# A change to a kernel

A Trainium2 kernel in raw Bass. Each change is traced through the code before it is run; then its result is given, and at the end why.

## The inputs

From the reference program:

~~~python
kernel_name = 'mk_xattn_ffn_d1_seqx_r2_837a37'
~~~

The reference program's inputs, by name, type and shape:

~~~text
x: float32 [4, 1024, 1024]
ctx_1024: float32 [4, 1024, 512]
L0_xattn_in_proj_w: float32 [1024, 512]
L0_xattn_conv_w: float32 [1024, 4]
L0_xattn_conv_b: float32 [1024]
L0_xattn_x_proj_w: float32 [64, 1024]
L0_xattn_dt_proj_w: float32 [1024, 32]
L0_xattn_dt_proj_b: float32 [1024]
L0_xattn_A_log: float32 [1024, 16]
L0_xattn_D: float32 [1024]
L0_ffn_switch_w: float32 [8, 1048576]
L0_ffn_switch_b: float32 [8]
L0_ffn_w1: float32 [8, 64, 64]
L0_ffn_b1: float32 [8, 64]
L0_ffn_w2: float32 [8, 64, 64]
L0_ffn_b2: float32 [8, 64]
L0_ffn_w3: float32 [1024, 1024]
L0_ffn_b3: float32 [1024]
~~~

## The kernel

This version passes the check below. Parts that the changes do not touch are left out, as marked.

~~~python
from contextlib import ExitStack
import concourse.bass as bass
from concourse import mybir
F32 = mybir.dt.float32
U32 = mybir.dt.uint32
ALU = mybir.AluOpType
ACT = mybir.ActivationFunctionType
AX = mybir.AxisListType
P = 128
NB, L, DI, DM = 4, 1024, 1024, 512
T = 512
TH = L // T
TB = T // P
J = DI // P
N = 16
DR = 32
DC = 4
E = 8
HD = 64
DK = DM // P
EPS = 1e-5
PAIRS = N // 2
CH = T + DC - 1
SD = 128
QD = 128
NQ = DI // QD
B3 = 64
RA = 4
RH = 3
SLOTS = PAIRS
STEPS = TH * J
AHEAD = 10
UR = 2 * J
S, F0, F1, F2 = 0, 1, 2, 3
class Plan:
    def __init__(self, scan, old):
        self.scan, self.old = scan, old
        self.slots = [[] for _ in range(STEPS * SLOTS)]
        rows = []
        if scan:
            for st in range(STEPS):
                t = SLOTS * st
                self.add(t + 1, "v", st)
                if st % J == J - 2:
                    self.add(t + 3, "x_proj", st // J)
                self.add(t + 4, "in_proj", st)
                self.add(t + 6, "zT", st)
            for k in range(J):
                rows.append((37 + 4 * k, "ln1", k))
                self.add(40 + 4 * k, "ln1_stats", k)
            self.add(124, "ln1_rstd")
            self.add(126, "ln1_shift")
        if old:
            for k in range(TB):
                self.logits(TB + k, 4 + 5 * k, 3, rows, F0 + k % 2)
            self.add(30, "logit_sum")
            self.add(31, "route")
            for u, turned, hidden, tiles in (
                (0, [32, 34, 37, 39], 41, [59 + 9 * i // 4 for i in range(NQ)]),
                (1, [78, 80, 83, 85], 87, [105 + 9 * i // 4 for i in range(NQ)]),
            ):
                for k in range(TB):
                    rows.append((turned[k] - 4, "turn", u, k))
                    self.add(turned[k] - 1, "renorm", u, k)
                    self.add(turned[k], "turn", u, k)
                    self.add(turned[k] + 2, "turned", u, k)
                for hp in range(J):
                    self.add(hidden + 2 * hp + 2, "expert_out", u, hp)
                    self.add(hidden + 2 * hp + 4, "out_add", u, hp)
                for hp in range(J):
                    self.add(hidden + 2 * hp, "hidden", u, hp)
                    self.add(hidden + 2 * hp + 2, "gelu", u, hp)
                for i in range(NQ):
                    self.add(tiles[i - 1] if i else hidden, "w3_load", u, i)
                    self.add(tiles[i], "res_load", u, i)
                    self.add(tiles[i], "tile", u, i)
                    self.add(tiles[i] + 3, "tile_out", u, i)
        if scan:
            for k in range(TB):
                self.logits(k, 99 + 5 * k, 3, rows, F2)
        self.row = {}
        for i, (t, *what) in enumerate(sorted(rows, key=lambda r: r[0])):
            self.row[tuple(what)] = i
            self.slots[t].insert(0, ("row_load", *what))
        self.rows = len(rows)
        self.use, self.uses = {}, [0, 0, 0, 0]
        for slot in self.slots:
            for what, *args in slot:
                for name, bank in self.banks(what, args):
                    self.use[name] = (bank, self.uses[bank])
                    self.uses[bank] += 1
    def add(self, t, *what):
        self.slots[t].append(what)
    def logits(self, k, t, span, rows, bank):
        rows.append((t, "logits", k))
        self.add(t + 3, "stats", k)
        self.add(t + 3, "rstd", k)
        self.add(t + 5, "shift", k)
        self.add(t + 6, "norm", k)
        loads = DI // SD
        for i in range(loads):
            at = t + 6 + i * span // loads
            self.add(at - 2, "sw_load", k, i)
            self.add(at, "logit", k, i, bank)
        self.add(t + 7 + span, "diagonal", k)
    @staticmethod
    def banks(what, args):
        if what in ("in_proj", "x_proj", "zT", "v"):
            return [((what, *args), S)]
        if what == "logit" and args[1] == 0:
            return [(("logit", args[0]), args[2])]
        if what == "logit_sum":
            return [(("logit_sum",), F2)]
        if what in ("turn", "hidden"):
            return [((what, *args, 0), F0), ((what, *args, 1), F1)]
        if what == "expert_out":
            return [((what, *args), F2)]
        if what == "tile":
            return [((what, *args), F0 + args[1] % 2)]
        return []
FIRST, NEXT, LAST = Plan(True, False), Plan(True, True), Plan(False, True)
LEAD_USES = (AHEAD // 2 + 2, AHEAD // 2, 0, 0)
def build(nc, x, ctxT, w_inT, conv_w, conv_b, x_projT, dt_projT, dt_b, A_log, D, sw, sw_b,
          w1T, b1, w2T, b2, w3T, b3, out):
    x1_d = nc.dram_tensor("x1_scratch", (NB, L, DI), F32, kind="Internal").ap()
    bc_d = nc.dram_tensor("bc_scratch", (NB * TH + 1, 2 * N, T), F32, kind="Internal").ap()
    with ExitStack() as ctx:
        def sb(name, shape, dt=F32):
            return ctx.enter_context(nc.sbuf_tensor(name, shape, dt))
        counts = []
        def sem(name, start=0):
            s = ctx.enter_context(nc.semaphore(name))
            counts.append((s, 1 + start))
            return s
        ident = sb("ident", [P, P])
        ones = sb("ones", [P, P])
        diag = sb("diag", [P, 32])
        iota = sb("iota", [P, E])
        half = sb("half", [P, 1])
        xpw = sb("xpw", [P, J, DR + 2 * N])
        dtw = sb("dtw", [B3 + 1, DI])
        cw = sb("cw", [P, J, DC])
        cb = sb("cb", [P, J])
        Dv = sb("Dv", [P, J])
        Av = sb("Av", [P, J * N])
        b1c = sb("b1c", [P, E])
        b2c = sb("b2c", [P, E])
        swb = sb("swb", [P, E])
        ctxs = sb("ctxs", [P, DK, T])
        win = sb("win", [P, 2, DK, P])
        xpad = sb("xpad", [P, CH])
        halo = sb("halo", [P, J, DC - 1])
        cacc = sb("cacc", [P, T])
        u = sb("u", [P, UR, T])
        dtaug = sb("dtaug", [DR + 1, TH, T])
        Bb = sb("Bb", [P, N, T])
        Cb = sb("Cb", [P, N, T])
        du = sb("du", [P, T])
        delta = sb("delta", [P, 2, T])
        dA = sb("dA", [P, RA, T])
        h = sb("h", [P, 2 * RH, T])
        state = sb("state", [P, J * N])
        Dd = sb("Dd", [P, P])
        xz = sb("xz", [P, T])
        szT = sb("szT", [P, TB, P])
        xt = sb("xt", [P, TB, P])
        mv1 = sb("mv1", [P, J, 2])
        r1 = sb("r1", [P, J])
# ... lines 169 to 171 left out
        mv = sb("mv", [P, 2])
        r2 = sb("r2", [P, 2 * TB])
        nm2 = sb("nm2", [P, 2 * TB])
        sww = sb("sww", [P, 2, E, SD])
        lgm = sb("lgm", [P, E, 32])
        lgr = sb("lgr", [P, 2 * TB, E])
        rt = sb("rt", [P, 7, E])
        idx = sb("idx", [P, E], U32)
# ... lines 180 to 183 left out
        b2s = sb("b2s", [P, 1])
        xT = sb("xT", [P, J, T])
        hs = sb("hs", [P, 2, T])
        w3q = sb("w3q", [P, 2, J, QD])
        res = sb("res", [P, 2, TB, QD])
        bcs = cacc[DR:DR + 2 * N, :]
        w12 = hs[:].rearrange("p i (e f) -> p i e f", e=E)
        wt = sww[:, 0].rearrange("p e s -> p (e s)")[:, 0:E * HD].rearrange("p (e f) -> p e f", e=E)
        duB = ctx.enter_context(nc.psum_tensor("duB", [P, 3, T], F32))
        yT = ctx.enter_context(nc.psum_tensor("yT", [P, TB, P], F32))
        dense = ctx.enter_context(nc.psum_tensor("dense", [P, 4, T], F32))
# ... lines 195 to 204 left out
        experts_loaded = sem("experts_loaded")
        w3_loaded = [sem(f"w3_loaded{p}") for p in (0, 1)]
        res_loaded = [sem(f"res_loaded{p}") for p in (0, 1)]
        out_stored = [sem(f"out_stored{p}") for p in (0, 1)]
# ... lines 209 to 212 left out
        evac = [sem(f"evac{s}") for s in range(4)]
# ... lines 214 to 250 left out
        o_done = sem("o_done")
        w3_done = sem("w3_done", start=1)
        settled = sem("settled")
        CONSTS = 13
        MASKS = 3
# ... lines 256 to 259 left out
        def settle(eng):
            eng.sem_inc(settled, 1)
        def turns(eng, slot):
            for t in range(STEPS * SLOTS):
                slot(0, FIRST, t)
            with eng.Fori(1, NB) as b:
                for t in range(STEPS * SLOTS):
                    slot(b, NEXT, t)
            for t in range(STEPS * SLOTS):
                slot(NB, LAST, t)
        def count(plan, b, name):
            bank, at = plan.use[name]
            if plan is FIRST:
                return LEAD_USES[bank] + at
            return NEXT.uses[bank] * (b - 1) + (LEAD_USES[bank] + FIRST.uses[bank] + at)
        def filled_last_step(plan, b, st, what):
            if st:
                return count(plan, b, (what, st - 1)) + 1
            return NEXT.uses[S] * (b - 1) + (LEAD_USES[S] + FIRST.use[(what, STEPS - 1)][1] + 1)
        def bank_of(plan, name):
            return plan.use[name][0]
        def row_at(plan, b, what):
            i = plan.row[what]
            if plan is FIRST:
                return i % 2, J // 2 + i // 2
            return i % 2, NEXT.rows // 2 * (b - 1) + (J // 2 + FIRST.rows // 2 + i // 2)
        def late(plan, t, q):
            return t % SLOTS == q and (t >= SLOTS or plan is not FIRST) and (plan.scan or t < SLOTS)
        def chunk_block(G):
            return G // STEPS, G // J % TH, G % J
        def wrap(b):
            return b % NB
        def f_index(b, k):
            return 2 * TB * b + k
        def logit_batch(b, k):
            return b - 1 if k >= TB else b
        @block.sync
        def _(sync):
            e = sync
            def load_row(p, src):
                e.dma_start(row[:, p, :], src.rearrange("o p d -> p (o d)")).then_inc(row_loaded[p], 16)
            def load_win(G, j):
                e.dma_start(win[:, G % 2], w_inT[:, j * P:(j + 1) * P].rearrange("(k p) e -> p k e", p=P)) \
                    .then_inc(win_loaded[G % 2], 16)
            def load_ctx(b, th):
                e.dma_start(ctxs[:], ctxT[bass.ds(b, 1), :, th * T:(th + 1) * T]
                            .rearrange("o (k p) t -> p (o k) t", p=P)).then_inc(ctx_loaded, 16)
            def load_bc(c, q):
                for i, dst in ((0, Bb), (N, Cb)):
                    e.dma_start(dst[:, 2 * q:2 * q + 2, :], bc_d[bass.ds(c, 1), i + 2 * q:i + 2 * q + 2, :]
                                .rearrange("o n t -> (o n) t").partition_broadcast(P)).then_inc(bc_loaded[q], 16)
            def load_xz(b, th, j):
                e.dma_start(xz[:], x[bass.ds(b, 1), j * P:(j + 1) * P, th * T:(th + 1) * T]
                            .rearrange("o e t -> (o e) t")).then_inc(xz_loaded, 16)
# ... lines 314 to 316 left out
            with nc.allow_non_contiguous_dma(reason="small weights, once"):
                for dst, src in (
# ... lines 319 to 327 left out
                    (swb[:], sw_b.partition_broadcast(P)),
                    (dtw[B3:B3 + 1], b3.rearrange("(o d) -> o d", o=1)),
                    (dtw[0:DR], dt_projT),
                    (dtw[DR:DR + 1], dt_b),
                ):
                    e.dma_start(dst, src).then_inc(const_loaded, 16)
            for G in range(2, AHEAD + 1):
                if G <= J and G >= 1:
                    k = G - 2
                    if k >= 2:
# ... lines 338 to 353 left out
            def reload_bc(g, c, q):
                if q == 0:
                    e.wait_ge(bc_stored, 1 + 16 * (c + 1))
                    settle(e)
                e.wait_ge(duB_done, 1 + N * g + 2 * q + 2)
                settle(e)
                e.wait_ge(prod_done, 1 + 1 + PAIRS * g + q + 1)
                settle(e)
                load_bc(c, q)
            def slot(b, plan, t):
# ... lines 364 to 371 left out
                if plan.scan:
                    th, j = divmod(st, J)
                    if q == 5:
                        e.wait_ge(xin_done, 1 + g + AHEAD + 1)
                        settle(e)
                        load_win(st + AHEAD + 1, (st + AHEAD + 1) % J)
                    if q == 6 and j == J - 3:
                        e.wait_ge(xin_done, 1 + g + AHEAD + 2)
                        settle(e)
                        load_ctx(wrap(b + 1), th)
                    if q == 6 and j == J - 2:
                        e.wait_ge(evac[S], 1 + count(plan, b, ("x_proj", th)) + 1)
                        settle(e)
                        e.dma_start(bc_d[bass.ds(c + 1, 1)].rearrange("o n t -> (o n) t"), bcs) \
                            .then_inc(bc_stored, 16)
                    if j == J - 1 and q >= 2:
                        reload_bc(g, c + 1, q - 2)
                    if j == 0 and q < 2 and late(plan, t, q):
                        reload_bc(g - 1, c, PAIRS - 2 + q)
                    if q == 6:
# ... lines 392 to 395 left out
                    if q == 7:
                        e.wait_ge(zT_done, 1 + g + 1)
                        settle(e)
                        bo, th2, j2 = chunk_block(st + 1)
                        load_xz(wrap(b + 1) if bo else b, th2, j2)
                for what, *a in plan.slots[t]:
                    if what == "row_load":
                        p, filled = row_at(plan, b, tuple(a))
                        e.wait_ge(row_free[p], 1 + filled)
                        settle(e)
                        if a[0] == "ln1":
                            load_row(p, x[bass.ds(wrap(b + 1), 1), a[1] * P:(a[1] + 1) * P, :])
                        elif a[0] == "logits":
                            k = a[1]
                            e.wait_ge(x1_stored, 1 + 16 * (STEPS * b if k >= TB else STEPS * b + J))
                            settle(e)
                            load_row(p, x1_d[bass.ds(logit_batch(b, k), 1), k * P:(k + 1) * P, :])
                        else:
                            k = TB * a[1] + a[2]
                            settle(e)
                            load_row(p, x1_d[bass.ds(b - 1, 1), k * P:(k + 1) * P, :])
                    elif what == "sw_load":
                        k, i = a
                        if k == 0 and i == 0 and plan.old:
                            e.wait_ge(sel_step, 1 + 9 * b)
                            settle(e)
                        e.wait_ge(sw_used, 1 + (DI // SD) * f_index(logit_batch(b, k), k) + i)
                        settle(e)
                        e.dma_start(sww[:, i % 2], sw[:, k * P:(k + 1) * P, i * SD:(i + 1) * SD]
                                    .rearrange("e p d -> p e d")).then_inc(sww_loaded[i % 2], 16)
                    elif what == "logit_sum":
                        e.wait_ge(o_done, 1 + 2 * J * (b - 1))
                        settle(e)
                        for i, w in ((0, w1T), (1, w2T)):
                            for lo in (0, HD):
                                e.dma_start(w12[lo:lo + HD, i], w.rearrange("e r c -> r e c")) \
                                    .then_inc(experts_loaded, 16)
                    elif what == "w3_load":
                        uu, i = a
                        n = 2 * NQ * (b - 1) + NQ * uu + i
                        e.wait_ge(w3_done, 1 + n)
                        settle(e)
                        e.dma_start(w3q[:, i % 2], w3T[:, i * QD:(i + 1) * QD].rearrange("(k p) e -> p k e", p=P)) \
                            .then_inc(w3_loaded[i % 2], 16)
                    elif what == "res_load":
                        uu, i = a
                        e.wait_ge(out_stored[i % 2], 1 + 16 * (NQ * (b - 1) + NQ // 2 * uu + i // 2))
                        settle(e)
                        e.dma_start(res[:, i % 2], x1_d[bass.ds(b - 1, 1), uu * T:(uu + 1) * T, i * QD:(i + 1) * QD]
                                    .rearrange("o (k p) d -> p (o k) d", p=P)).then_inc(res_loaded[i % 2], 16)
                    elif what == "tile_out":
                        uu, i = a
                        e.wait_ge(evac[bank_of(plan, ("tile", uu, i))], 1 + count(plan, b, ("tile", uu, i)) + 1)
                        settle(e)
                        e.dma_start(out[bass.ds(b - 1, 1), uu * T:(uu + 1) * T, i * QD:(i + 1) * QD]
                                    .rearrange("o (k p) d -> p (o k) d", p=P), res[:, i % 2]) \
                            .then_inc(out_stored[i % 2], 16)
            turns(e, slot)
            for p in (0, 1):
                e.wait_ge(out_stored[p], 1 + 16 * NQ * NB)
        @block.gpsimd
        def _(pool):
# ... lines 458 to 463 left out
            def ln1_rstd(b):
                e.wait_ge(ln1_step, 1 + 3 * J * (b + 1))
                e.wait_ge(zn_done, 1 + STEPS * b)
                e.tensor_tensor(r1[:], mv1[:, :, 1], half[:, 0:1].broadcast_to([P, J]), ALU.pow).then_inc(ln1_rs, 1)
            ln1_rstd(0)
            def slot(b, plan, t):
# ... lines 470 to 490 left out
                for what, *a in plan.slots[t]:
                    if what == "rstd":
                        k = a[0]
                        f = f_index(logit_batch(b, k), k)
# ... lines 495 to 500 left out
        def _(pe):
            e = pe
            def in_proj(loads, par, bank, wait):
                e.wait_ge(win_loaded[par], 1 + 16 * loads)
                e.wait_ge(evac[bank], 1 + wait)
                for k in range(DK):
                    mm = e.matmul(dense[:, bank, :], win[:, par, k, :], ctxs[:, k, :],
                                  start=(k == 0), stop=(k == DK - 1))
                mm.then_inc(xin_done, 1)
            def x_proj(c, th, wait):
                e.wait_ge(u_done, 1 + J * (c + 1))
                e.wait_ge(evac[S], 1 + wait)
                for k in range(J):
                    mm = e.matmul(dense[0:DR + 2 * N, S, :], xpw[:, k, :], u[:, J * th + k, :],
                                  start=(k == 0), stop=(k == J - 1))
                mm.then_inc(xdbl_done, 1)
            def before_softplus(c, th, j, wait):
                e.wait_ge(dtrows_done, 1 + c + 1)
                e.wait_ge(evac[S], 1 + wait)
                e.matmul(dense[:, S, :], dtw[0:DR + 1, j * P:(j + 1) * P], dtaug[:, th, :], start=True, stop=True) \
                    .then_inc(v_done, 1)
            def sum_pair(g, q):
                e.wait_ge(prod_done, 1 + 1 + PAIRS * g + q + 1)
                for i in (0, 1):
                    for k in range(TB):
                        mm = e.matmul(yT[:, k, :], h[:, 2 * (q % RH) + i, k * P:(k + 1) * P], ident[:],
                                      is_transpose=True, start=False, stop=(q == PAIRS - 1 and i == 1),
                                      skip_group_check=True)
                mm.then_inc(prod_summed, 1)
            e.wait_ge(ctx_loaded, 1 + 16)
            for G in range(J):
# ... lines 532 to 540 left out
            def slot(b, plan, t):
# ... lines 542 to 546 left out
                for what, *a in plan.slots[t]:
                    name = (what, *a)
                    if what == "in_proj":
                        if (st + AHEAD) % J == 0:
                            e.wait_ge(ctx_loaded, 1 + 16 * (TH * b + (st + AHEAD) // J + 1))
                        in_proj(STEPS // 2 * b + (st + AHEAD) // 2 + 1, (st + AHEAD) % 2, S, count(plan, b, name))
                    elif what == "x_proj":
                        x_proj(c + 1, 1 - th, count(plan, b, name))
                    elif what == "zT":
                        e.wait_ge(zn_done, 1 + g + 1)
                        e.wait_ge(evac[S], 1 + count(plan, b, name))
                        for k in range(TB):
                            mm = e.transpose(dense[:, S, k * P:(k + 1) * P], xz[:, k * P:(k + 1) * P], ident[:])
                        mm.then_inc(zT_done, 1)
                    elif what == "v":
                        bo, th2, j2 = chunk_block(st + 1)
                        before_softplus(TH * (b + bo) + th2, th2, j2, count(plan, b, name))
                    elif what == "logit":
                        k, i, bank = a
                        f = f_index(logit_batch(b, k), k)
                        if i == 0:
                            e.wait_ge(norm_done, 1 + f + 1)
                            e.wait_ge(evac[bank], 1 + count(plan, b, ("logit", k)))
                        e.wait_ge(sww_loaded[i % 2], 1 + 16 * (f * (DI // SD // 2) + i // 2 + 1))
                        p = row_at(plan, b, ("logits", k))[0]
                        for n in range(SD // 32):
                            lo = i * SD + 32 * n
                            mm = e.matmul(dense[32 * n:32 * n + 32, bank, 0:32 * E], row[:, p, lo:lo + 32],
                                          sww[:, i % 2, :, 32 * n:32 * n + 32],
                                          start=(i == 0), stop=(i == DI // SD - 1))
                        mm.then_inc(sw_used, 1)
                    elif what == "logit_sum":
                        e.wait_ge(lgr_done, 1 + 2 * TB * b)
                        e.wait_ge(evac[F2], 1 + count(plan, b, name))
                        for k in range(2 * TB):
                            mm = e.matmul(dense[:, F2, 0:E], ones[:], lgr[:, k, :], start=(k == 0),
                                          stop=(k == 2 * TB - 1))
                        mm.then_inc(lg_done, 1)
                    elif what == "turn":
                        uu, k = a
                        f = 2 * TB * (b - 1) + TB * uu + k
                        p = row_at(plan, b, name)[0]
                        e.wait_ge(renorm_done, 1 + f + 1)
                        for i in (0, 1):
                            e.wait_ge(evac[F0 + i], 1 + count(plan, b, (*name, i)))
                            for n in range(J // 2):
                                d = (J // 2) * i + n
                                mm = e.transpose(dense[:, F0 + i, n * P:(n + 1) * P], row[:, p, d * P:(d + 1) * P],
                                                 ident[:])
                            mm.then_inc(tr_done, 1)
                    elif what == "hidden":
                        uu, hp = a
                        if hp == 0:
                            e.wait_ge(sel_step, 1 + 9 * b)
                            for i in (0, 1):
                                last = ("turn", uu, TB - 1, i)
                                e.wait_ge(evac[F0 + i], 1 + count(plan, b, last) + 1)
                        for i in (0, 1):
                            e.wait_ge(evac[F0 + i], 1 + count(plan, b, (*name, i)))
                            e.matmul(dense[:, F0 + i, :], w1s[HD * i:HD * i + HD].rearrange("p k f -> p (k f)"),
                                     xT[HD * i:HD * i + HD, hp, :], start=True, stop=True).then_inc(hid_done, 1)
                    elif what == "expert_out":
                        uu, hp = a
                        for i in (0, 1):
                            e.wait_ge(evac[F0 + i], 1 + count(plan, b, ("hidden", uu, hp, i)) + 1)
                        e.wait_ge(evac[F2], 1 + count(plan, b, name))
                        for i in (0, 1):
                            mm = e.matmul(dense[HD * i:HD * i + HD, F2, :], w2s[:], hs[:, i, :],
                                          start=True, stop=True)
                        mm.then_inc(o_done, 1)
                    elif what == "tile":
                        uu, i = a
                        bank = bank_of(plan, name)
                        if i == 0:
                            e.wait_ge(evac[F2], 1 + count(plan, b, ("expert_out", uu, J - 1)) + 1)
                        e.wait_ge(w3_loaded[i % 2], 1 + 16 * (NQ * (b - 1) + NQ // 2 * uu + i // 2 + 1))
                        e.wait_ge(evac[bank], 1 + count(plan, b, name))
                        for k in range(TB):
                            part = dense[:, bank, k * QD:(k + 1) * QD]
                            e.matmul(part, ones[B3:B3 + 1, :], dtw[B3:B3 + 1, i * QD:(i + 1) * QD],
                                     start=True, stop=False)
                            for d in range(J):
                                mm = e.matmul(part, xT[:, d, k * P:(k + 1) * P], w3q[:, i % 2, d, :],
                                              start=False, stop=(d == J - 1))
                        mm.then_inc(w3_done, 1)
                if plan.scan:
                    if q == 1:
                        e.wait_ge(yg_done, 1 + g)
                        e.wait_ge(Dd_done, 1 + g + 1)
                        for k in range(TB):
                            e.matmul(yT[:, k, :], u[:, st, k * P:(k + 1) * P], Dd[:], start=(k == 0), stop=False,
                                     skip_group_check=True)
                    if q >= 1:
                        sum_pair(g, q - 1)
            turns(e, slot)
        @block.scalar
        def _(act):
            e = act
            e.wait_ge(const_loaded, 1 + 16 * CONSTS)
            e.activation(Av[:], Av[:], ACT.Exp).then_inc(a_ready, 1)
            def pad(G, bank):
                e.wait_ge(conv_step, 1 + 6 * G)
                e.wait_ge(xin_done, 1 + 1 + G + 1)
                e.copy(xpad[:, DC - 1:CH], dense[:, bank, :]).then_inc(evac[bank], 1)
            def silu_u(G, slot_u):
                e.wait_ge(conv_step, 1 + 6 * G + 5)
                e.activation(u[:, slot_u, :], cacc[:], ACT.Silu).then_inc(u_done, 1)
            def split_rows(c, th):
                e.wait_ge(xdbl_done, 1 + c + 1)
                e.copy(dtaug[0:DR, th, :], dense[0:DR, S, :]).then_inc(dtrows_done, 1)
                e.copy(bcs, dense[DR:DR + 2 * N, S, :]).then_inc(evac[S], 1)
            def softplus_a(g, p):
                e.wait_ge(v_done, 1 + g + 1)
                e.activation(delta[:, p, :], dense[:, S, :], ACT.Abs).then_inc(sp_step, 1)
                e.wait_ge(sp_step, 1 + 3 * g + 1)
                e.activation(delta[:, p, :], delta[:, p, :], ACT.Exp, scale=-1.0).then_inc(sp_step, 1)
            def softplus_b(g, p):
                e.wait_ge(sp_step, 1 + 3 * g + 2)
                e.activation(delta[:, p, :], delta[:, p, :], ACT.Ln, bias=1.0).then_inc(sp_step, 1)
            def exp_ln_table():
                e.preload_act_table_set("natural_log_exp_and_others")
            for G in range(J):
                pad(G, G % 2)
                silu_u(G, G)
            split_rows(0, 0)
            for G in range(J, AHEAD):
                pad(G, G % 2)
                silu_u(G, G)
            e.wait_ge(masks, 1 + MASKS)
            softplus_a(0, 0)
            softplus_b(0, 0)
            e.wait_ge(a_ready, 3)
            def slot(b, plan, t):
                st, q = divmod(t, SLOTS)
                g, c = STEPS * b + st, TH * b + st // J
                if late(plan, t, 2):
# ... lines 683 to 686 left out
                    e.wait_ge(zT_done, 1 + g)
                    e.activation(szT[:].rearrange("p k e -> p (k e)"), dense[:, S, :], ACT.Silu) \
                        .then_inc(evac[S], 1)
                    exp_ln_table()
                if plan.scan:
                    th, j = divmod(st, J)
                    if q == 0:
                        e.wait_ge(prod_summed, 1 + PAIRS * g + 1)
                        e.activation(Dd[:], ident[:], ACT.Copy, scale=Dv[:, j:j + 1]).then_inc(Dd_done, 1)
                        if plan is FIRST and st == 0:
                            e.wait_ge(evac[S], 1 + LEAD_USES[S])
                        else:
                            e.wait_ge(evac[S], 1 + filled_last_step(plan, b, st, "v"))
                    for n in (2 * q, 2 * q + 1):
# ... lines 701 to 709 left out
                    if q == 4:
                        softplus_a(g + 1, (st + 1) % 2)
                        softplus_b(g + 1, (st + 1) % 2)
                    if q == 6 and j == J - 2:
                        split_rows(c + 1, 1 - th)
                    if q == 7:
                        pad(g + AHEAD, S)
                for what, *a in plan.slots[t]:
                    name = (what, *a)
                    if what == "norm":
                        k = a[0]
                        f = f_index(logit_batch(b, k), k)
                        p = row_at(plan, b, ("logits", k))[0]
                        e.wait_ge(nm_done, 1 + f + 1)
                        e.activation(row[:, p, :], row[:, p, :], ACT.Identity, scale=r2[:, k:k + 1],
                                     bias=nm2[:, k:k + 1]).then_inc(norm_done, 1)
                    elif what == "route":
                        e.wait_ge(route_step, 1 + 5 * (b - 1) + 2)
                        e.activation(rt[:, 1, :], rt[:, 0, :], ACT.Exp, bias=rt[:, 6, 0:1],
                                     accum_out=rt[:, 6, 1:2]).then_inc(pexp_done, 1)
                    elif what == "renorm":
                        uu, k = a
                        f = 2 * TB * (b - 1) + TB * uu + k
                        p, filled = row_at(plan, b, ("turn", uu, k))
                        e.wait_ge(row_loaded[p], 1 + 16 * (filled + 1))
                        e.activation(row[:, p, :], row[:, p, :], ACT.Identity, scale=r2[:, TB * uu + k:TB * uu + k + 1],
                                     bias=nm2[:, TB * uu + k:TB * uu + k + 1]).then_inc(renorm_done, 1)
                    elif what == "turned":
                        uu, k = a
                        f = 2 * TB * (b - 1) + TB * uu + k
                        for i in (0, 1):
                            e.wait_ge(tr_done, 1 + 2 * f + i + 1)
                            e.wait_ge(w3_done, 1 + 1 + 2 * NQ * (b - 1) + NQ * uu)
                            e.copy(xT[:, (J // 2) * i:(J // 2) * (i + 1), k * P:(k + 1) * P],
                                   dense[:, F0 + i, :].rearrange("p (d t) -> p d t", t=P)).then_inc(evac[F0 + i], 1)
                    elif what == "gelu":
                        uu, hp = a
# ... lines 747 to 750 left out
                        for i in (0, 1):
                            e.wait_ge(hid_done, 1 + 2 * n + i + 1)
                            e.activation(hs[:, i, :], dense[:, F0 + i, :], ACT.Gelu, bias=b1s[:]) \
                                .then_inc(evac[F0 + i], 1)
                        if plan.scan:
                            exp_ln_table()
            turns(e, slot)
        @block.vector
        def _(dve):
            e = dve
            e.memset(ones[:], 1.0).then_inc(masks, 1)
            e.memset(half[:, 0:1], -0.5).then_inc(masks, 1)
            e.memset(dtaug[DR:DR + 1], 1.0).then_inc(masks, 1)
# ... lines 764 to 773 left out
            def conv_a(G, bank, evacs, th, j, stored):
# ... lines 775 to 777 left out
                if th == 0:
                    e.memset(xpad[:, 0:DC - 1], 0.0).then_inc(conv_step, 1)
                else:
                    e.tensor_copy(xpad[:, 0:DC - 1], halo[:, j, :]).then_inc(conv_step, 1)
                e.wait_ge(evac[bank], 1 + evacs)
# ... lines 783 to 786 left out
            def tap(G, k, j):
                e.wait_ge(conv_step, 1 + 6 * G + DC - k)
                e.scalar_tensor_tensor(out=cacc[:], in0=xpad[:, k:k + T], scalar=cw[:, j, k:k + 1], in1=cacc[:],
                                       op0=ALU.mult, op1=ALU.add).then_inc(conv_step, 1)
            def conv_b(G, j):
                tap(G, 1, j)
                tap(G, 0, j)
                e.tensor_copy(halo[:, j, :], xpad[:, T:CH]).then_inc(conv_step, 1)
                e.wait_ge(conv_step, 1 + 6 * G + 6)
            def ln1_stats(b, k, p, filled):
                n = 3 * J * b + 3 * k
                e.wait_ge(row_loaded[p], 1 + 16 * (filled + 1))
                e.bn_stats(bst[:, 0, :], row[:, p, 0:T]).then_inc(ln1_step, 1)
                e.bn_stats(bst[:, 1, :], row[:, p, T:DI]).then_inc(row_free[p], 1)
                e.wait_ge(ln1_step, 1 + n + 1)
                e.wait_ge(row_free[p], 1 + filled + 1)
                settle(e)
                e.bn_aggr(mv1[:, k, :], bst[:].rearrange("p a b -> p (a b)")).then_inc(ln1_step, 1)
                e.wait_ge(ln1_step, 1 + n + 2)
                e.tensor_scalar(mv1[:, k, 1:2], mv1[:, k, 1:2], EPS, None, ALU.add).then_inc(ln1_step, 1)
                e.wait_ge(ln1_step, 1 + n + 3)
            def ln1_shift(b):
                e.wait_ge(ln1_rs, 1 + b + 1)
                e.scalar_tensor_tensor(out=nm1[:], in0=mv1[:, :, 0], scalar=-1.0, in1=r1[:], op0=ALU.mult,
                                       op1=ALU.mult).then_inc(ln1_done, 1)
                e.wait_ge(ln1_done, 1 + b + 1)
            def softplus_c(g, p, waits):
                e.wait_ge(sp_step, 1 + 3 * g + 3)
                e.scalar_tensor_tensor(out=delta[:, p, :], in0=dense[:, S, :], scalar=0.0, in1=delta[:, p, :],
                                       op0=ALU.max, op1=ALU.add).then_inc(evac[S], 1)
                e.wait_ge(evac[S], 1 + waits + 1)
            for G in range(AHEAD):
                evacs = G // 2 + 1 + (1 if G >= J and G % 2 == 0 else 0)
                conv_a(G, G % 2, evacs, G // J, G % J, 16 * (G // J))
                conv_b(G, G % J)
                if G >= 2:
                    ln1_stats(0, G - 2, G % 2, (G - 2) // 2)
            ln1_shift(0)
            softplus_c(0, 0, AHEAD // 2 + 1)
            def slot(b, plan, t):
                st, q = divmod(t, SLOTS)
                g, c = STEPS * b + st, TH * b + st // J
                th, j = divmod(st, J)
                if plan.scan and late(plan, t, 0):
                    conv_b(g - 1 + AHEAD, (st - 1 + AHEAD) % J)
                if late(plan, t, 2):
# ... lines 833 to 835 left out
                for what, *a in plan.slots[t]:
                    name = (what, *a)
                    if what == "stats":
                        k = a[0]
                        f = f_index(logit_batch(b, k), k)
                        p, filled = row_at(plan, b, ("logits", k))
                        e.wait_ge(row_loaded[p], 1 + 16 * (filled + 1))
                        for i in (0, 1):
# ... lines 844 to 848 left out
                        e.tensor_scalar(mv[:, 1:2], mv[:, 1:2], EPS, None, ALU.add).then_inc(mv_step, 1)
                    elif what == "shift":
                        k = a[0]
                        f = f_index(logit_batch(b, k), k)
# ... lines 853 to 855 left out
                        e.wait_ge(nm_done, 1 + f + 1)
                    elif what == "diagonal":
                        k = a[0]
                        f = f_index(logit_batch(b, k), k)
                        bank = bank_of(plan, ("logit", k))
                        e.wait_ge(sw_used, 1 + 1 + (DI // SD) * (f + 1))
                        p, filled = row_at(plan, b, ("logits", k))
                        e.sem_inc(row_free[p], 1)
                        e.tensor_tensor(lgm[:], dense[:, bank, 0:32 * E].rearrange("p (e i) -> p e i", i=32),
                                        diag[:].unsqueeze(1).broadcast_to([P, E, 32]), ALU.mult) \
                            .then_inc(evac[bank], 1)
                        e.wait_ge(evac[bank], 1 + count(plan, b, ("logit", k)) + 1)
                        e.tensor_reduce(lgr[:, k, :], lgm[:], AX.X, ALU.add).then_inc(lgr_done, 1)
                        e.wait_ge(lgr_done, 1 + f + 1)
                    elif what == "turned":
                        f = 2 * TB * (b - 1) + TB * a[0] + a[1]
                        e.wait_ge(tr_done, 1 + 2 * f + 2)
                        e.sem_inc(row_free[row_at(plan, b, ("turn", *a))[0]], 1)
                    elif what == "route":
                        route(b, count(plan, b, ("logit_sum",)))
                    elif what == "out_add":
                        uu, hp = a
                        e.wait_ge(o_done, 1 + 2 * J * (b - 1) + J * uu + hp + 1)
                        e.scalar_tensor_tensor(out=xT[:, hp, :], in0=dense[:, F2, :], scalar=b2s[:], in1=xT[:, hp, :],
                                               op0=ALU.add, op1=ALU.add).then_inc(evac[F2], 1)
                    elif what == "tile_out":
                        uu, i = a
                        bank = bank_of(plan, ("tile", uu, i))
                        e.wait_ge(w3_done, 1 + 1 + 2 * NQ * (b - 1) + NQ * uu + i + 1)
                        e.wait_ge(res_loaded[i % 2], 1 + 16 * (NQ * (b - 1) + NQ // 2 * uu + i // 2 + 1))
                        e.tensor_tensor(res[:, i % 2], dense[:, bank, :].rearrange("p (k d) -> p k d", d=QD),
                                        res[:, i % 2], ALU.add).then_inc(evac[bank], 1)
                    elif what == "ln1_stats":
                        ln1_stats(b + 1, a[0], *row_at(plan, b, ("ln1", a[0])))
                    elif what == "ln1_shift":
                        ln1_shift(b + 1)
                if not plan.scan:
                    return
                if q == SLOTS - 1:
                    conv_a(g + AHEAD, S, count(plan, b, ("in_proj", st)) + 1, (st + AHEAD) // J % TH, (st + AHEAD) % J,
                           16 * (c + 2))
                def bank(n):
                    return (N * st + n) % 3
                def times_b(n):
                    e.wait_ge(h_done, 1 + RA - 1 + N * g + (0 if st == 0 and n == 0 else n - 2))
                    if j == 0 and n % 2 == 0:
                        e.wait_ge(bc_loaded[n // 2], 1 + 32 * (c + 1))
                    e.tensor_tensor(duB[:, bank(n), :], du[:], Bb[:, n, :], ALU.mult).then_inc(duB_done, 1)
# ... lines 904 to 907 left out
                for n in (2 * q, 2 * q + 1):
# ... lines 909 to 912 left out
                    if n % 2 == 0:
                        e.wait_ge(prod_summed, 1 + PAIRS + PAIRS * g + (q - RH + 1 if q >= RH else min(q - 1, 0)))
                    if th:
                        e.wait_ge(saved, 1 + PAIRS * (J * (b + 1)))
                    e.tensor_tensor_scan(h[:, 2 * (q % RH) + n % 2, :], dA[:, n % RA, :], duB[:, bank(n), :],
                                         state[:, j * N + n:j * N + n + 1] if th else 0.0, ALU.mult, ALU.add) \
                        .then_inc(h_done, 1)
                if q == SLOTS // 2:
                    softplus_c(g + 1, (st + 1) % 2, count(plan, b, ("v", st)))
            def route(b, before):
                r, n = 5 * (b - 1), 9 * (b - 1)
                e.wait_ge(lg_done, 1 + b)
                e.tensor_tensor(rt[:, 0, :], dense[:, F2, 0:E], swb[:], ALU.add).then_inc(evac[F2], 1)
                e.wait_ge(evac[F2], 1 + before + 1)
                settle(e)
                e.max(rt[:, 4, :], rt[:, 0, :]).then_inc(route_step, 1)
# ... lines 929 to 972 left out
def kernel(**inputs):
# ... lines 974 to 977 left out
    def get(name):
        return _np.asarray(inputs[name])
    laid = {
        "x": get("x"),
# ... lines 982 to 998 left out
    }
    nc = _bacc.Bacc("TRN2", target_bir_lowering=False, num_devices=1)
    arrays, args = {}, []
    for name, a in laid.items():
        a = _np.ascontiguousarray(a)
        arrays[f"in_{name}"] = a
        args.append(nc.dram_tensor(f"in_{name}", a.shape, _mybir.dt.from_np(a.dtype), kind="ExternalInput").ap())
    args.append(nc.dram_tensor("out_0", (NB, L, DI), _mybir.dt.float32, kind="ExternalOutput").ap())
# ... lines 1007 to 1010 left out
~~~

## The check

Each version is built for the chip and then run in the instruction-level simulator with its race detector on. The run must end, and the outputs must be finite and agree with the reference within bounds. A version can fail by a data race, a semaphore race, a deadlock, NaN or inf, wrong values, a read of memory that it has not written, or a refusal by the build. The simulator fills memory that was never written with NaN and refuses most reads of bytes that still belong to an earlier tile.

## Change 1, to the kernel above

~~~diff
--- before.py
+++ after.py
@@ -46,18 +46,18 @@
                 self.add(t + 4, "in_proj", st)
                 self.add(t + 6, "zT", st)
             for k in range(J):
-                rows.append((37 + 4 * k, "ln1", k))
-                self.add(40 + 4 * k, "ln1_stats", k)
+                rows.append((41 + 4 * k, "ln1", k))
+                self.add(44 + 4 * k, "ln1_stats", k)
             self.add(124, "ln1_rstd")
             self.add(126, "ln1_shift")
         if old:
             for k in range(TB):
-                self.logits(TB + k, 4 + 5 * k, 3, rows, F0 + k % 2)
-            self.add(30, "logit_sum")
-            self.add(31, "route")
+                self.logits(TB + k, [4, 5, 16, 21][k], 9 + 5 * k, 3, rows, F0 + k % 2)
+            self.add(32, "logit_sum")
+            self.add(33, "route")
             for u, turned, hidden, tiles in (
-                (0, [32, 34, 37, 39], 41, [59 + 9 * i // 4 for i in range(NQ)]),
-                (1, [78, 80, 83, 85], 87, [105 + 9 * i // 4 for i in range(NQ)]),
+                (0, [34, 36, 39, 41], 43, 61),
+                (1, [80, 82, 85, 87], 89, 107),
             ):
                 for k in range(TB):
                     rows.append((turned[k] - 4, "turn", u, k))
@@ -71,13 +71,15 @@
                     self.add(hidden + 2 * hp, "hidden", u, hp)
                     self.add(hidden + 2 * hp + 2, "gelu", u, hp)
                 for i in range(NQ):
-                    self.add(tiles[i - 1] if i else hidden, "w3_load", u, i)
-                    self.add(tiles[i], "res_load", u, i)
-                    self.add(tiles[i], "tile", u, i)
-                    self.add(tiles[i] + 3, "tile_out", u, i)
+                    at = [tiles + 9 * (TB * i + k) // 16 for k in range(TB)]
+                    self.add(at[0] - 2, "w3_load", u, i)
+                    self.add(at[0], "res_load", u, i)
+                    for k in range(TB):
+                        self.add(at[k], "tile", u, i, k)
+                    self.add(at[-1] + 2, "tile_out", u, i)
         if scan:
             for k in range(TB):
-                self.logits(k, 99 + 5 * k, 3, rows, F2)
+                self.logits(k, 100 + 5 * k, 104 + 5 * k, 3, rows, F2)
         self.row = {}
         for i, (t, *what) in enumerate(sorted(rows, key=lambda r: r[0])):
             self.row[tuple(what)] = i
@@ -91,18 +93,18 @@
                     self.uses[bank] += 1
     def add(self, t, *what):
         self.slots[t].append(what)
-    def logits(self, k, t, span, rows, bank):
-        rows.append((t, "logits", k))
-        self.add(t + 3, "stats", k)
-        self.add(t + 3, "rstd", k)
-        self.add(t + 5, "shift", k)
-        self.add(t + 6, "norm", k)
+    def logits(self, k, load, t, span, rows, bank):
+        rows.append((load, "logits", k))
+        self.add(t, "stats", k)
+        self.add(t, "rstd", k)
+        self.add(t + 2, "shift", k)
+        self.add(t + 3, "norm", k)
         loads = DI // SD
         for i in range(loads):
-            at = t + 6 + i * span // loads
+            at = t + 3 + i * span // loads
             self.add(at - 2, "sw_load", k, i)
             self.add(at, "logit", k, i, bank)
-        self.add(t + 7 + span, "diagonal", k)
+        self.add(t + 4 + span, "diagonal", k)
     @staticmethod
     def banks(what, args):
         if what in ("in_proj", "x_proj", "zT", "v"):
@@ -115,8 +117,8 @@
             return [((what, *args, 0), F0), ((what, *args, 1), F1)]
         if what == "expert_out":
             return [((what, *args), F2)]
-        if what == "tile":
-            return [((what, *args), F0 + args[1] % 2)]
+        if what == "tile" and args[2] == 0:
+            return [(("tile", *args[:2]), F0 + args[1] % 2)]
         return []
 FIRST, NEXT, LAST = Plan(True, False), Plan(True, True), Plan(False, True)
 LEAD_USES = (AHEAD // 2 + 2, AHEAD // 2, 0, 0)
@@ -615,20 +617,21 @@
                                           start=True, stop=True)
                         mm.then_inc(o_done, 1)
                     elif what == "tile":
-                        uu, i = a
-                        bank = bank_of(plan, name)
-                        if i == 0:
-                            e.wait_ge(evac[F2], 1 + count(plan, b, ("expert_out", uu, J - 1)) + 1)
-                        e.wait_ge(w3_loaded[i % 2], 1 + 16 * (NQ * (b - 1) + NQ // 2 * uu + i // 2 + 1))
-                        e.wait_ge(evac[bank], 1 + count(plan, b, name))
-                        for k in range(TB):
-                            part = dense[:, bank, k * QD:(k + 1) * QD]
-                            e.matmul(part, ones[B3:B3 + 1, :], dtw[B3:B3 + 1, i * QD:(i + 1) * QD],
-                                     start=True, stop=False)
-                            for d in range(J):
-                                mm = e.matmul(part, xT[:, d, k * P:(k + 1) * P], w3q[:, i % 2, d, :],
-                                              start=False, stop=(d == J - 1))
-                        mm.then_inc(w3_done, 1)
+                        uu, i, k = a
+                        bank = bank_of(plan, ("tile", uu, i))
+                        if k == 0:
+                            if i == 0:
+                                e.wait_ge(evac[F2], 1 + count(plan, b, ("expert_out", uu, J - 1)) + 1)
+                            e.wait_ge(w3_loaded[i % 2], 1 + 16 * (NQ * (b - 1) + NQ // 2 * uu + i // 2 + 1))
+                            e.wait_ge(evac[bank], 1 + count(plan, b, ("tile", uu, i)))
+                        part = dense[:, bank, k * QD:(k + 1) * QD]
+                        e.matmul(part, ones[B3:B3 + 1, :], dtw[B3:B3 + 1, i * QD:(i + 1) * QD],
+                                 start=True, stop=False)
+                        for d in range(J):
+                            mm = e.matmul(part, xT[:, d, k * P:(k + 1) * P], w3q[:, i % 2, d, :],
+                                          start=False, stop=(d == J - 1))
+                        if k == TB - 1:
+                            mm.then_inc(w3_done, 1)
                 if plan.scan:
                     if q == 1:
                         e.wait_ge(yg_done, 1 + g)
~~~

### Trace

1. The diff, hunk by hunk.
- Hunk 1 (`Plan.__init__`): ln1 loads move to 41+4k and stats to 44+4k. Logits TB+k load at 4, 5, 16, 21 with base 9+5k. `logit_sum` moves to 32 and `route` to 33, and expert phases shift by 2 slots. This touches `row`, `sww`, banks F0..F2.
- Hunk 2: each `tile` becomes four items (u, i, k) at `tiles + 9*(4i+k)//16`, with `w3_load` at at[0]-2, `res_load` at at[0], `tile_out` at at[3]+2. Logits k<TB load at 100+5k, base 104+5k.
- Hunk 3: `logits` gains `load`; stats t, shift t+2, norm and first logit t+3, diagonal t+4+span.
- Hunk 4: `banks` counts a tile only at k == 0, under `("tile", u, i)`.
- Hunk 5 (PE): waits at k == 0, one part per item, `w3_done` increment at k == 3.

2. Row order in NEXT: logits 4, 5, 16, 21; turns 30, 32, 35, 37; ln1 41..69; turns 76, 78, 81, 83; logits 100, 105, 110, 115. That is 24 rows with no ties. FIRST has 12 and LAST 12, so `i % 2` and `NEXT.rows // 2` remain consistent.

3. Can a row be overwritten while used? `e.wait_ge(row_free[p], 1 + filled)` stands before every load. Row 1 at slot 5 needs the previous plan's row 23, freed by the diagonal at 126 (119+7). Row 2 at 16 needs diagonal 0 at 9+7 = 16, and row 3 at 21 needs diagonal 21. Turn rows 4 and 5 (30, 32) need diagonals 26 and 31. Every overwrite is guarded.

4. Can these waits form a cycle? Sync at 35 waits for the vector's `turned` at 36; 37 waits for 38; 81 for 82; 83 for 84. Each needs turns and renorms of already loaded rows. Sync at 110 waits for diagonal 0 at 104+7 = 111, whose last logits are at 109. Sync at 115 waits for diagonal 116. The `load_ctx` of slot 110 (q 6, j 5) is issued before the item loop. ln1 row 8 at 41 needs `turned` at 41. The last ln1 stats, at 72, precede `ln1_rstd` at 124. No cycle appears in printed lines.

5. The `sww` loads. The diagonal waits for `1 + 1 + 8*(f+1)`, so `sw_used` starts one higher and load i waits for logit i-2. For k=0, `sw_load` (0,2) at 105 needs logit (0,0) at PE 107. PE 107 runs tile (1,0,0) first, which needs `w3_load` at 105. The old items are appended before the scan logits, so that load is issued before the stall. Logit (0,0) needs the F2 evacuation of `expert_out` 7: `out_add` at 89+14+4 = 107 on the vector, an item ahead of its scan. It closes.

6. The same stall at 110, until PE 112: PE 111 starts tile (1,2) (9*8//16 = 4), whose `w3_load` was at 109 and whose bank F0 is freed by `tile_out` (1,0) at 110. That vector item uses the `res_load` of 107. PE 113 starts tile 3, whose `w3_load` at 111 precedes the `sw_load` items there. Stall 115 to 117: tile 4 at 116 uses `w3_load` 114. Stall 120 to 122: tile 7 at 122 uses `w3_load` 120, earlier in that slot's list. At 117, `sw_load` (2,7) waits for logit 5 at PE 118; the `bcs` store follows at sync 118 and `conv_a` at vector 119 comes after. Its inner lines are partly left out, but no printed line makes PE 118 need it.

7. The early logits: norms at 12, 17, 22, 27, sync stalls at 10, 15, 20, 25. Sync at 15 stalls after `load_xz`. The row load at 16 follows and is first needed by stats at 19. Row 3 at 21 waits for PE 22 through the stall, then is used at 24. PE 22 needs shift 21, not stats 24, so no loop. Slot 12's `in_proj` uses a window loaded at slot 5.

8. `w3q` reuse. `w3_done` starts at 1, so `1 + n` means n-1 tiles done, including tile i-2. For u=0 the loads are at 59, 61, 63, 65, 68, 70, 72, 74, and tiles finish at 62, 64, 67, 69, 71, 73, 76, 78. Load 2 at 63 follows tile 0 at 62; load 7 at 74 follows tile 5 at 73. The increment sits on the last matmul; the Trainium skill's TensorE page says matmuls complete in program order, so it covers all four parts.

9. `res` reuse. For u=0, loads are at 61, 63, 65, 67, 70, 72, 74, 76 and outputs at 64, 66, 69, 71, 73, 75, 78, 80. Load 2 at 65 waits for the store issued at 64; load 7 at 76 for that at 75. u=1 is the same plus 46: last tile 124, last output 126, inside the 128 slots. If sync issued a load first, `out_stored` would hang; each is issued after its store.

10. Does splitting the tile harm PSUM? Each part opens with `start=True` and closes with d == 7 inside one item. A later part's start clears the bank's written bits; the Trainium skill's PSUM page says only bits are cleared, not data. Earlier parts are finished and never accumulate again. Work between parts uses S, F2 and yT, or the other tile bank only after its tile. Part k writes columns 128k..128k+127, so all 512 are written before `tile_out`.

11. Does the bank count match? `banks` registers `("tile", u, i)` only for `args[2] == 0`, and PE, vector and sync all look up that three-part name. Tile 7 of u=0 in F1 is evacuated at vector 80; turn (1,0) at PE 80 waits for its `evac`. The vector reaches that item before its slot 80 scan, and its scan waits lag PE by at least one slot. F2 order: k=3 logit freed at 126, `logit_sum` at 32, `expert_out` from 45.

12. `xT`, `r2`, `hs`, `wt`. `turned` waits for `w3_done` of all eight tiles of the preceding phase, so spread tiles are safe. r2 columns 0..3 are rewritten from 104, last renorm of u=0 at 40. Columns 4..7 are rewritten from 9, last renorm of u=1 at 86. `w12` loads at 32, before `route` at 33 and gelu from 45. `wt` in `sww[:,0]` has its last logit read at 29; the next `sw_load` (105) waits for `sel_step`. The body of `route` is partly left out, unchanged.

13. Operands: shapes, dtypes, partition starts and allocations are unchanged; no new name is read before its write. The leftover `name` in the tile branch is unused.

14. Weighing: no printed line gives a fault. The riskiest access is the interleaving of split tiles and logits around slots 105 to 124, where sync stalls on `sw_used`; it is closed by `self.add(at[0] - 2, "w3_load", u, i)`, appended ahead of the scan logits. Omitted parts of `slot` leave some risk. The forecast is a pass.

Verdict before the run: it passes the check (chance of passing: 85 in 100).

### Result

The version passed the check.

## Why change 1 passed

A near version deadlocked:

~~~text
DeadlockException: Deadlock detected!
simulate(): machine quiescent with 12 timeline(s) still parked — deadlock:
  Core 0: SP waits for DVE, DVE waits for SP.
  The program has branches, so an instruction said to be still to come may never run.
  Core 0: SP is stuck at I-1080 (EventSemaphore, just before kernel.py:302): row_free0 (Sem157) is 14 and must be >= 15. DVE I-16677 (EventSemaphore, just before kernel.py:867) adds 1 on each pass of its loop, and DVE is stuck in that loop at I-17423; 17 more instructions would add to it.
[cut]
~~~

From that version to this one:

~~~diff
--- before.py
+++ after.py
@@ -47,6 +47,6 @@
                 self.add(t + 6, "zT", st)
             for k in range(J):
-                rows.append((37 + 4 * k, "ln1", k))
-                self.add(40 + 4 * k, "ln1_stats", k)
+                rows.append((41 + 4 * k, "ln1", k))
+                self.add(44 + 4 * k, "ln1_stats", k)
             self.add(124, "ln1_rstd")
             self.add(126, "ln1_shift")
~~~

The narrowest place is row double-buffering around slot 37. Rows are numbered by a stable sort, but `self.slots[t].insert(0, ("row_load", *what))` reverses two loads that share a slot.

In the near version `(37, "ln1", 0)` ties with `("turn", 0, 3)`, whose load is at 41-4 = 37. ln1 was appended first, so it gets row 7 and the turn gets row 8, yet sync issues the turn first. Row 8 needs buffer 0 back from row 6, `("turn", 0, 2)`, which the vector frees in `turned` at 39+2 = 41. The vector first reaches `ln1_stats` at 40, which needs row 7, and that load sits behind the blocked one on sync.

The message fits in numbers: at b=1, row 8 gives `filled` = 4+6+4 = 14, so the wait is for 15, and `row_free0` is 14. It does not print the vector's wait, only that DVE waits for SP. By the code the vector cannot pass `ln1_stats` at 40 before row 7 is loaded, so it never reaches the `turned` at 41 that would free row 6.

With `rows.append((41 + 4 * k, "ln1", k))`, turn (0,3) is row 7 at 37 and needs only row 5, freed at 38. ln1 0 is row 8 at 41 and waits for `turned` at 41, ahead of its stats at 44. The kernel before the change had the turn load at 35 and ln1 at 37, so no tie.

The deciding rule comes from the code: blocking waits on an in-order queue must follow the order in which rows are freed when the blocked load's release comes after a consumer of the load queued behind it.

On a chip. No chip run of this version is shown, and a pass in the simulator leaves that open.

The trace in hindsight. The forecast was right. Steps 2 and 4 decided it: "24 rows with no ties" and "ln1 row 8 at 41 needs `turned` at 41", both confirmed by recount. The trace never says why a tie would matter, namely that `insert(0, ...)` reverses the issue order against the row numbers, nor sets the stats at 44 beside that wait. Step 14 puts the greatest risk at slots 105 to 124; the near run shows a tighter place at 37 to 41. Steps 6 and 12 lean on bodies partly left out, `conv_a` and `route`. The pass settles these doubts for the simulator.

To carry over. When a static schedule shifts loads that share a double buffer, check for two loads in one slot: compare their issue order with their buffer numbering, and see whether the blocked load's release comes after a consumer of the load queued behind it.
